# A change to a kernel

A Trainium2 kernel in Tile for eight cores. Each change is traced through the code before it is run; then its result is given, and at the end why.

## The inputs

From the reference program:

~~~python
kernel_name = 'mk_flamingo_gated_d1_seqx_r4_3bbf6c'
~~~

The reference program's inputs, by name, type and shape, before any split over the cores:

~~~text
x: bfloat16 [16, 256, 256]
ctx_1024: bfloat16 [16, 256, 256]
g_xattn: bfloat16 [1]
g_ffn: bfloat16 [1]
L0_xattn_Wq: bfloat16 [256, 256]
L0_xattn_bq: bfloat16 [256]
L0_xattn_Wk: bfloat16 [256, 256]
L0_xattn_bk: bfloat16 [256]
L0_xattn_Wv: bfloat16 [256, 256]
L0_xattn_bv: bfloat16 [256]
L0_xattn_Wo: bfloat16 [256, 256]
L0_xattn_bo: bfloat16 [256]
L0_ffn_w_router: bfloat16 [256, 8]
L0_ffn_w1: bfloat16 [8, 256, 512]
L0_ffn_w3: bfloat16 [8, 256, 512]
L0_ffn_w2: bfloat16 [8, 512, 256]
L0_ffn_ws1: bfloat16 [256, 512]
L0_ffn_ws3: bfloat16 [256, 512]
L0_ffn_ws2: bfloat16 [512, 256]
~~~

## The kernel

This version passes the check below.

~~~python
from concourse import mybir
import concourse.bass as bass
dt = mybir.dt
AF = mybir.ActivationFunctionType
ALU = mybir.AluOpType
AX = mybir.AxisListType
BF, F32 = dt.bfloat16, dt.float32
CAP = 128.0
UNSAFE_SQ = 1.0
def input_shard_spec():
    ax = ("core_a", "core_b", "hbm")
    return {"x": (ax, None, None), "ctx_1024": (ax, None, None)}
def kernel(tc, ins, outs):
    nc = tc.nc
    x, ctx, out = ins["x"], ins["ctx_1024"], outs[0]
    w = {k[3:]: v for k, v in ins.items() if k.startswith("L0_")}
    with (
        tc.sbuf_pool(name="cst", bufs=1) as C,
        tc.sbuf_pool(name="wk", bufs=3) as W,
        tc.psum_pool(name="ps2", bufs=2) as P2,
        tc.psum_pool(name="ps3", bufs=3) as P3,
        tc.psum_pool(name="ps1", bufs=1) as P1,
    ):
        ones = C.tile([128, 128], BF, name="ones")
        nc.vector.memset(ones[:], 1.0)
        zrow = C.tile([128, 512], BF, name="zrow")
        nc.vector.memset(zrow[:], 0.0)
        ident = C.tile([128, 128], BF, name="ident")
        nc.gpsimd.affine_select(out=ident[:], in_=ones[:], compare_op=ALU.is_equal, fill=0.0, base=0,
                                pattern=[[-1, 128]], channel_multiplier=1)
        mhalf = C.tile([128, 2], F32, name="mhalf")
        nc.vector.memset(mhalf[:], -0.5)
        wn = {nm: C.tile([128, 2, 256], BF, name=nm + "_n") for nm in ("Wk", "Wq", "Wv", "Wo")}
        x_sb = C.tile([128, 2, 2, 256], BF, name="x_sb")
        c_sb = C.tile([128, 2, 2, 256], BF, name="c_sb")
        def ldw(eng, nm):
            eng.dma_start(out=wn[nm][:], in_=w["xattn_" + nm][:, :].rearrange("(t p) d -> p t d", p=128))
        def ldc(eng, b):
            eng.dma_start(out=c_sb[:, b], in_=ctx[b].rearrange("(t p) d -> p t d", p=128))
        def ldx(eng, g):
            eng.dma_start(out=x_sb[:, g], in_=x[:, g * 128:(g + 1) * 128, :].rearrange("b p d -> p b d"))
        bqr = C.tile([1, 256], BF, name="bqr")
        bvb = C.tile([128, 256], BF, name="bvb")
        bob = C.tile([128, 256], BF, name="bob")
        gx = C.tile([128, 2], BF, name="gx")
        wr = C.tile([128, 2, 8], BF, name="wr")
        ldx(nc.sync, 0)
        ldc(nc.scalar, 0)
        ldw(nc.sync, "Wk")
        ldw(nc.scalar, "Wq")
        warm = C.tile([128, 2], F32, name="warm")
        nc.scalar.activation(warm[:], mhalf[:], AF.Exp)
        nc.sync.dma_start(out=bqr[:], in_=w["xattn_bq"][None, :])
        ldw(nc.sync, "Wv")
        nc.sync.dma_start(out=bvb[:], in_=w["xattn_bv"][None, :].to_broadcast([128, 256]))
        ldc(nc.sync, 1)
        ldx(nc.sync, 1)
        nc.sync.dma_start(out=gx[:, 0:1], in_=ins["g_xattn"][None, :].to_broadcast([128, 1]))
        nc.sync.dma_start(out=gx[:, 1:2], in_=ins["g_ffn"][None, :].to_broadcast([128, 1]))
        ldw(nc.sync, "Wo")
        nc.sync.dma_start(out=bob[:], in_=w["xattn_bo"][None, :].to_broadcast([128, 256]))
        nc.sync.dma_start(out=wr[:], in_=w["ffn_w_router"][:, :].rearrange("(k p) e -> p k e", p=128))
        ws1 = C.tile([128, 2, 512], BF, name="ws1")
        ws3 = C.tile([128, 2, 512], BF, name="ws3")
        ws2 = C.tile([128, 4, 256], BF, name="ws2")
        nc.sync.dma_start(out=ws1[:], in_=w["ffn_ws1"][:, :].rearrange("(k p) h -> p k h", p=128))
        nc.sync.dma_start(out=ws3[:], in_=w["ffn_ws3"][:, :].rearrange("(k p) h -> p k h", p=128))
        nc.sync.dma_start(out=ws2[:], in_=w["ffn_ws2"][:, :].rearrange("(k p) d -> p k d", p=128))
        w1 = C.tile([128, 8, 2, 512], BF, name="w1")
        w3 = C.tile([128, 8, 2, 512], BF, name="w3")
        w2 = C.tile([128, 8, 4, 256], BF, name="w2")
        for e in range(8):
            nc.sync.dma_start(out=w1[:, e], in_=w["ffn_w1"][e].rearrange("(k p) h -> p k h", p=128))
            nc.sync.dma_start(out=w3[:, e], in_=w["ffn_w3"][e].rearrange("(k p) h -> p k h", p=128))
            nc.sync.dma_start(out=w2[:, e], in_=w["ffn_w2"][e].rearrange("(k p) d -> p k d", p=128))
        pm = P1.tile([128, 512], F32, name="pm", tag="o")
        def warm_pe(n, cols=512):
            for _ in range(n):
                nc.tensor.matmul(pm[:, 0:cols], ones[:], zrow[:, 0:cols], start=True, stop=True)
        warm_pe(6)
        V = C.tile([128, 2, 2, 16, 17], BF, name="V")
        nc.gpsimd.memset(V[:, :, :, :, 16:17], 1.0)
        hb = C.tile([128, 8], BF, name="hb")
        with nc.allow_low_precision("sums of zeros and a single one"):
            nc.vector.tensor_reduce(hb[:], ident[:].rearrange("p (j d) -> p j d", d=16), axis=AX.X, op=ALU.add)
        mcol = C.tile([128, 2], F32, name="mcol")
        nc.vector.tensor_reduce(mcol[:], hb[:].rearrange("p (i r) -> p r i", r=2), axis=AX.X, op=ALU.add)
        ltri = C.tile([128, 128], BF, name="ltri")
        nc.gpsimd.affine_select(out=ltri[:], in_=ones[:], compare_op=ALU.is_gt, fill=0.0, base=0,
                                pattern=[[1, 128]], channel_multiplier=-1)
        iota1 = C.tile([128, 128], BF, name="iota1")
        nc.gpsimd.iota(iota1[:], pattern=[[1, 128]], base=1, channel_multiplier=0, allow_small_or_imprecise_dtypes=True)
        bcol = C.tile([128, 2], F32, name="bcol")
        tg = C.tile([128, 2], F32, name="tg")
        def tr(dst, src):
            nc.tensor.transpose(dst, src, ident[:])
        def copy(eng, dst, src):
            if eng == "a":
                nc.scalar.copy(dst, src)
            else:
                nc.vector.tensor_copy(dst, src)
        def wT(nm, eng, scale=None, P=P3, tag="m"):
            t = C.tile([128, 2, 256], BF, name=nm + "_T")
            pt = P.tile([128, 2, 2, 128], BF, name="pt", tag=tag)
            for k in range(2):
                for r in range(2):
                    tr(pt[:, k, r, :], wn[nm][:, r, k * 128:(k + 1) * 128])
            if scale is not None:
                nc.vector.tensor_scalar(t[:], pt[:].rearrange("p k r f -> p k (r f)"), scale, None, ALU.mult)
            else:
                copy(eng, t[:], pt[:].rearrange("p k r f -> p k (r f)"))
            return t
        def transT(srcs, dst, eng):
            pt = P3.tile([128, 2, 2, 128], BF, name="pt", tag="m")
            for i, s in enumerate(srcs):
                for k in range(2):
                    tr(pt[:, k, i, :], s[:, k * 128:(k + 1) * 128])
            copy(eng, dst, pt[:].rearrange("p k r f -> p k (r f)"))
        def layernorm(src, dst, eng=None):
            n = src.shape[1]
            st = W.tile([128, n, 6], F32, name="st", tag="st")
            mv = W.tile([128, n, 2], F32, name="mv", tag="mv")
            for i in range(n):
                nc.vector.bn_stats(st[:, i, :], src[:, i, :])
                nc.vector.bn_aggr(mv[:, i, :], st[:, i, :])
            ve = W.tile([128, n], F32, name="ve", tag="ve")
            nc.vector.tensor_scalar(ve[:], mv[:, :, 1], 1e-5, None, ALU.add)
            rs = W.tile([128, n], F32, name="rs", tag="rs")
            nc.gpsimd.tensor_tensor(rs[:], ve[:], mhalf[:, 0:n], ALU.pow)
            for i in range(n):
                (eng or nc.vector).tensor_scalar(dst[:, i, :], src[:, i, :], mv[:, i, 0:1], rs[:, i:i + 1], ALU.subtract, ALU.mult)
        kT = C.tile([128, 2, 2, 256], BF, name="kT")
        qr = C.tile([128, 2, 2, 256], BF, name="qr")
        qT = C.tile([128, 2, 2, 2, 2, 128], BF, name="qT")
        xn = C.tile([128, 2, 2, 256], BF, name="xn")
        cT = C.tile([128, 2, 2, 256], BF, name="cT")
        xnT = C.tile([128, 2, 2, 256], BF, name="xnT")
        def kproj(b, h, eng):
            pp = P3.tile([128, 256], F32, name="pp", tag="m")
            for k in range(2):
                nc.tensor.matmul(pp[:], wkT[:, k, h * 128:(h + 1) * 128], cT[:, b, k, :], start=k == 0, stop=k == 1)
            copy(eng, kT[:, b, h], pp[:])
        def vproj(b):
            pp = P3.tile([128, 2, 256], F32, name="pp", tag="m")
            for t in range(2):
                for k in range(2):
                    nc.tensor.matmul(pp[:, t, :], cT[:, b, k, t * 128:(t + 1) * 128], wvT[:, k, :], start=k == 0, stop=k == 1)
            for t in range(2):
                nc.vector.tensor_tensor(V[:, b, t, :, 0:16], pp[:, t].rearrange("p (h d) -> p h d", d=16),
                                        bvb[:].rearrange("p (h d) -> p h d", d=16), ALU.add)
        def xtrans(g, bs, eng):
            n = len(bs)
            pt = P3.tile([128, 2, n * 128], BF, name="pt", tag="m")
            for i, b in enumerate(bs):
                for k in range(2):
                    tr(pt[:, k, i * 128:(i + 1) * 128], xn[:, g, b, k * 128:(k + 1) * 128])
            copy(eng, xnT[:, g, :, bs[0] * 128:(bs[0] + n) * 128], pt[:])
        def qproj(g, bs, h, eng):
            n = len(bs) * 128
            cols = slice(bs[0] * 128, bs[0] * 128 + n)
            pp = P3.tile([128, n], F32, name="pp", tag="m")
            for k in range(2):
                nc.tensor.matmul(pp[:], wqT[:, k, h * 128:(h + 1) * 128], xnT[:, g, k, cols], start=k == 0, stop=k == 1)
            if eng == "a":
                nc.scalar.activation(qr[:, g, h, cols], pp[:], AF.Identity, bias=bcol[:, h:h + 1])
            else:
                nc.vector.tensor_scalar(qr[:, g, h, cols], pp[:], bcol[:, h:h + 1], None, ALU.add)
            for par in range(2):
                nc.vector.tensor_scalar(qT[:, g, par, h].rearrange("p b t -> p (b t)")[:, cols], qr[:, g, h, cols],
                                        mcol[:, par:par + 1], None, ALU.mult)
        x2 = C.tile([128, 2, 2, 256], F32, name="x2")
        xb = C.tile([128, 2, 2, 256], F32, name="xb")
        xn2 = C.tile([128, 2, 2, 256], BF, name="xn2")
        xn2T = C.tile([128, 2, 2, 256], BF, name="xn2T")
        pos, pTs = {}, {}
        def S(j):
            g, b, h, ip = j // 8, (j // 4) % 2, (j // 2) % 2, 2 * (j % 2)
            ps = P2.tile([128, 2, 2, 2, 128], F32, name="ps", tag="s")
            for kc in range(2):
                for i in range(2):
                    r = 32 * (ip + i)
                    nc.tensor.matmul(ps[:, i, kc], kT[r:r + 32, b, h, kc * 128:(kc + 1) * 128],
                                     qT[r:r + 32, g, :, h, b, :], start=True, stop=True)
            pT = W.tile([128, 2, 2, 2, 128], BF, name="pT", tag="pT", bufs=4)
            nc.scalar.activation(pT[:], ps[:], AF.Exp, scale=0.25)
            pTs[j] = pT
        def PV(j):
            b, h, ip = (j // 4) % 2, (j // 2) % 2, 2 * (j % 2)
            if j % 4 == 0:
                pos[j // 4] = P1.tile([128, 16, 17], F32, name="po", tag="o")
            po, pT = pos[j // 4], pTs[j]
            for i in range(2):
                for par in range(2):
                    hd = h * 8 + 2 * (ip + i) + par
                    for kc in range(2):
                        nc.tensor.matmul(po[:, hd, :], pT[:, i, kc, par, :], V[:, b, kc, hd, :], start=kc == 0, stop=kc == 1)
        ons, oTs = {}, {}
        def norm(u):
            po = pos[u]
            rec = W.tile([128, 16], F32, name="rec", tag="rec")
            nc.vector.reciprocal(rec[:], po[:, :, 16])
            on = W.tile([128, 256], BF, name="on", tag="on")
            nc.vector.tensor_tensor(on[:].rearrange("p (h d) -> p h d", d=16), po[:, :, 0:16],
                                    rec[:].unsqueeze(2).to_broadcast([128, 16, 16]), ALU.mult)
            ons[u] = on
        def post1a(u):
            g, b = u // 2, u % 2
            on = ons[u]
            pt = P3.tile([128, 256], BF, name="pt", tag="m")
            for k in range(2):
                tr(pt[:, k * 128:(k + 1) * 128], on[:, k * 128:(k + 1) * 128])
            oT = W.tile([128, 256], BF, name="oT", tag="oT")
            nc.vector.tensor_copy(oT[:], pt[:])
            oTs[u] = oT
        def post1b(u):
            g, b = u // 2, u % 2
            oT = oTs[u]
            pw = P3.tile([128, 256], F32, name="pw", tag="m")
            for k in range(2):
                nc.tensor.matmul(pw[:], oT[:, k * 128:(k + 1) * 128], woT[:, k, :], start=k == 0, stop=k == 1)
            nc.vector.tensor_tensor(x2[:, g, b, :], pw[:], xb[:, g, b, :], ALU.add)
            layernorm(x2[:, g, b:b + 1, :], xn2[:, g, b:b + 1, :])
        lgs = [C.tile([128, 2, 8], F32, name=f"lg{g}") for g in range(2)]
        def post2(u):
            g, b = u // 2, u % 2
            pt2 = P3.tile([128, 2, 128], BF, name="pt2", tag="m")
            for k in range(2):
                tr(pt2[:, k, :], xn2[:, g, b, k * 128:(k + 1) * 128])
            nc.vector.tensor_copy(xn2T[:, g, :, b * 128:(b + 1) * 128], pt2[:])
            pl = P3.tile([128, 8], F32, name="pl", tag="m")
            for k in range(2):
                nc.tensor.matmul(pl[:], xn2T[:, g, k, b * 128:(b + 1) * 128], wr[:, k, :], start=k == 0, stop=k == 1)
            nc.vector.tensor_copy(lgs[g][:, b, :], pl[:])
        M = C.tile([128, 2, 2, 8], BF, name="M")
        cwb = C.tile([128, 2, 2, 8], BF, name="cwb")
        rks = [C.tile([128, 2, 8], F32, name=f"rk{g}") for g in range(2)]
        cw2 = C.tile([128, 2, 2, 8], F32, name="cw2")
        csort = C.tile([128, 2, 8], F32, name="csort")
        ctop = C.tile([128, 2, 8], F32, name="ctop")
        code = C.tile([1, 2], dt.int32, name="code")
        codes = [None, None]
        frac8 = C.tile([128, 8], F32, name="frac8")
        nc.gpsimd.iota(frac8[:], pattern=[[1, 8]], base=0, channel_multiplier=0, allow_small_or_imprecise_dtypes=True)
        unsafe = C.tile([1, 1], F32, name="unsafe")
        def bounds():
            sqk = C.tile([128, 2, 2, 256], BF, name="sqk")
            sqq = C.tile([128, 2, 2, 256], BF, name="sqq")
            for b in range(2):
                nc.gpsimd.tensor_tensor(sqk[:, b], kT[:, b], kT[:, b], ALU.mult)
            for g in range(2):
                nc.gpsimd.tensor_tensor(sqq[:, g], qr[:, g], qr[:, g], ALU.mult)
            pb = P3.tile([128, 2, 8, 8], F32, name="pb", tag="m")
            for i, sq in enumerate((sqk, sqq)):
                for j in range(8):
                    nc.tensor.matmul(pb[:, i, j, :], sq[:, j // 4, (j // 2) % 2, (j % 2) * 128:(j % 2 + 1) * 128], hb[:], start=True, stop=True)
            mk = W.tile([128, 2], BF, name="mk", tag="mk")
            nc.vector.tensor_reduce(mk[:], pb[:].rearrange("p i j h -> p i (j h)"), axis=AX.X, op=ALU.max)
            pk = P3.tile([1, 2, 128], F32, name="pk", tag="m")
            for i in range(2):
                nc.tensor.matmul(pk[:, i, :], mk[:, i:i + 1], ident[:], start=True, stop=True)
            kk = W.tile([1, 2], F32, name="kk", tag="kk")
            nc.vector.tensor_reduce(kk[:], pk[:], axis=AX.X, op=ALU.max)
            nc.vector.tensor_scalar(unsafe[:], kk[:, 0:1], kk[:, 1:2], UNSAFE_SQ, ALU.mult, ALU.is_gt)
            nc.vector.tensor_scalar(unsafe[:], unsafe[:], 4.0, None, ALU.mult)
        def flags(g):
            pn = P3.tile([128, 8], F32, name="pn", tag="m")
            for b in range(2):
                nc.tensor.matmul(pn[:], ones[:], M[:, g, b, :], start=b == 0, stop=b == 1)
            nc.vector.scalar_tensor_tensor(csort[:, g], frac8[:], 1.0 / 16.0, pn[:], ALU.mult, ALU.add)
            cf = W.tile([1, 9], F32, name="cf", tag="cf")
            nc.vector.tensor_scalar(cf[:, 0:8], csort[0:1, g], CAP + 0.75, None, ALU.is_gt)
            nc.vector.tensor_copy(cf[:, 8:9], unsafe[:])
            cs = W.tile([1, 1], F32, name="cs", tag="cs")
            nc.vector.tensor_reduce(cs[:], cf[:], axis=AX.X, op=ALU.add)
            nc.vector.tensor_copy(code[:, g:g + 1], cs[:])
            codes[g] = nc.values_load(code[0:1, g:g + 1], min_val=0, max_val=12)
        def overflow(g, i):
            nc.vector.max(ctop[:, g], csort[:, g])
            sel = W.tile([128, 8], F32, name="sel", tag="sel")
            nc.vector.tensor_scalar(sel[:], csort[:, g], ctop[:, g, i:i + 1], None, ALU.is_equal)
            tmp = W.tile([128, 2, 8], F32, name="tmp", tag="tmp")
            ei = W.tile([128, 1], F32, name="ei", tag="ei")
            nc.vector.tensor_tensor(tmp[:, 0], sel[:], frac8[:], ALU.mult)
            nc.vector.tensor_reduce(ei[:], tmp[:, 0], axis=AX.X, op=ALU.add)
            eint = W.tile([1, 1], dt.int32, name="eint", tag="eint")
            nc.vector.tensor_copy(eint[:], ei[0:1, :])
            e = nc.tensor.value_load(eint[0:1, 0:1], min_val=0, max_val=7)
            rki = W.tile([128, 2], F32, name="rki", tag="rki")
            cwi = W.tile([128, 2], BF, name="cwi", tag="cwi")
            for src, dst in ((rks[g][:], rki), (cwb[:, g], cwi)):
                nc.vector.tensor_tensor(tmp[:], src, sel[:].unsqueeze(1).to_broadcast([128, 2, 8]), ALU.mult)
                with nc.allow_low_precision("one nonzero term"):
                    nc.vector.tensor_reduce(dst[:], tmp[:], axis=AX.X, op=ALU.add)
            G = W.tile([128, 2, 128], BF, name="Go", tag="Go", bufs=1)
            for t in range(2):
                nc.vector.tensor_scalar(G[:, t], iota1[:], CAP, rki[:, t:t + 1], ALU.add, ALU.is_equal)
            px = P3.tile([128, 2, 128], F32, name="pxo", tag="m")
            for k in range(2):
                for t in range(2):
                    nc.tensor.matmul(px[:, k], xn2[:, g, t, k * 128:(k + 1) * 128], G[:, t], start=t == 0, stop=t == 1)
            xo = W.tile([128, 2, 128], BF, name="xo", tag="xo", bufs=1)
            nc.vector.tensor_copy(xo[:], px[:])
            pc = P3.tile([128, 1], F32, name="pco", tag="m")
            for t in range(2):
                nc.tensor.matmul(pc[:], G[:, t], cwi[:, t:t + 1], start=t == 0, stop=t == 1)
            cs = W.tile([128, 1], F32, name="cso", tag="cso")
            nc.vector.tensor_scalar(cs[:], pc[:], tg3[:, 2:3], None, ALU.mult)
            pg = P3.tile([128, 2, 128], BF, name="pgo", tag="m")
            for t in range(2):
                tr(pg[:, t], G[:, t])
            gt = W.tile([128, 2, 128], BF, name="gto", tag="gto", bufs=1)
            nc.vector.tensor_copy(gt[:], pg[:])
            p = P2.tile([128, 2, 4, 128], F32, name="p", tag="s")
            for wi, wt in enumerate((w1, w3)):
                wf = wt[:].rearrange("p e k h -> p (e k h)")
                for c in range(4):
                    for k in range(2):
                        nc.tensor.matmul(p[:, wi, c], wf[:, bass.ds(e * 1024 + (k * 512 + c * 128), 128)], xo[:, k],
                                         start=k == 0, stop=k == 1)
            h = W.tile([128, 4, 128], BF, name="h", tag="h")
            act_mul(h[:], p[:, 0], p[:, 1], [128, 4, 128], False, None)
            py = P3.tile([128, 256], F32, name="py", tag="m")
            wf = w2[:].rearrange("p e c d -> p (e c d)")
            for c in range(4):
                nc.tensor.matmul(py[:], h[:, c], wf[:, bass.ds(e * 1024 + c * 256, 256)], start=c == 0, stop=c == 3)
            ys = W.tile([128, 256], BF, name="ys", tag="ys")
            nc.vector.tensor_scalar(ys[:], py[:], cs[:], None, ALU.mult)
            for t in range(2):
                nc.tensor.matmul(accs[g][:, t, :], gt[:, t], ys[:], start=False, stop=True, skip_group_check=True)
        def redo(g):
            for b in range(2):
                po = P3.tile([128, 16, 17], F32, name="po", tag="m")
                for hd in range(16):
                    h, i, par = hd // 8, (hd % 8) // 2, hd % 2
                    ps = P2.tile([128, 256], F32, name="psq", tag="s")
                    nc.tensor.matmul(ps[:], qT[32 * i:32 * i + 32, g, par, h, b, :], kT[32 * i:32 * i + 32, b, h, :], start=True, stop=True)
                    mx = W.tile([128, 1], F32, name="mx", tag="mx")
                    nc.vector.tensor_reduce(mx[:], ps[:], axis=AX.X, op=ALU.max)
                    nc.vector.tensor_scalar(mx[:], mx[:], -0.25, None, ALU.mult)
                    pe = W.tile([128, 256], BF, name="pe", tag="on")
                    nc.scalar.activation(pe[:], ps[:], AF.Exp, bias=mx[:], scale=0.25)
                    pt = P3.tile([128, 2, 128], BF, name="pt", tag="m")
                    for k in range(2):
                        tr(pt[:, k], pe[:, k * 128:(k + 1) * 128])
                    pT = W.tile([128, 2, 128], BF, name="pTr", tag="oT")
                    nc.vector.tensor_copy(pT[:], pt[:])
                    for k in range(2):
                        nc.tensor.matmul(po[:, hd, :], pT[:, k], V[:, b, k, hd, :], start=k == 0, stop=k == 1)
                u = 2 * g + b
                pos[u] = po
                norm(u)
                post1a(u)
                post1b(u)
                post2(u)
            route(g)
            nc.vector.tensor_scalar(cw2[:, g], cwb[:, g], tg3[:, 2:3], None, ALU.mult)
            for cp in range(2):
                SG1(g, cp, False)
            SG2(g, accs[g])
            for e in range(8):
                hs = W.tile([128, 4, 256], BF, name="hs", tag="hs")
                for cp in range(2):
                    p = P2.tile([128, 2, 2, 256], F32, name="p", tag="s")
                    for wi, wt in enumerate((w1, w3)):
                        for ci in range(2):
                            c = cp * 2 + ci
                            for k in range(2):
                                nc.tensor.matmul(p[:, wi, ci, :], wt[:, e, k, c * 128:(c + 1) * 128], xn2T[:, g, k, :],
                                                 start=k == 0, stop=k == 1)
                    act_mul(hs[:, cp * 2:cp * 2 + 2, :], p[:, 0], p[:, 1], [128, 2, 256], False, None)
                for t in range(2):
                    py = P3.tile([128, 256], F32, name="py", tag="m")
                    for c in range(4):
                        nc.tensor.matmul(py[:], hs[:, c, t * 128:(t + 1) * 128], w2[:, e, c, :], start=c == 0, stop=c == 3)
                    nc.vector.scalar_tensor_tensor(x2[:, g, t, :], py[:], cw2[:, g, t, e:e + 1], x2[:, g, t, :], ALU.mult, ALU.add)
        def route(g):
            lg = lgs[g]
            m8 = W.tile([128, 2, 8], F32, name="m8", tag="m8")
            for b in range(2):
                nc.vector.max(m8[:, b, :], lg[:, b, :])
            nc.vector.tensor_tensor(M[:, g], lg[:], m8[:, :, 1:2].to_broadcast([128, 2, 8]), ALU.is_ge)
            pr = P3.tile([128, 2, 8], F32, name="pr", tag="m")
            nc.tensor.matmul(pr[:, 0, :], ltri[:], M[:, g, 0, :], start=True, stop=True)
            nc.tensor.matmul(pr[:, 1, :], ltri[:], M[:, g, 1, :], start=True, stop=False)
            nc.tensor.matmul(pr[:, 1, :], ones[:], M[:, g, 0, :], start=False, stop=True)
            df = W.tile([128, 2, 8], F32, name="df", tag="df")
            nc.vector.tensor_tensor(df[:], lg[:], m8[:, :, 0:1].to_broadcast([128, 2, 8]), ALU.subtract)
            ex = W.tile([128, 2, 8], F32, name="ex", tag="ex")
            nc.scalar.activation(ex[:], df[:], AF.Exp)
            rk = rks[g]
            nc.vector.scalar_tensor_tensor(rk[:], pr[:], 1.0, M[:, g], ALU.add, ALU.mult)
            sm = W.tile([128, 2], F32, name="sm", tag="sm")
            nc.vector.tensor_reduce(sm[:], ex[:], axis=AX.X, op=ALU.add)
            rc = W.tile([128, 2], F32, name="rc", tag="rc")
            nc.vector.reciprocal(rc[:], sm[:])
            nc.vector.tensor_tensor(ex[:], ex[:], M[:, g], ALU.mult)
            nc.vector.tensor_tensor(cwb[:, g], ex[:], rc[:].unsqueeze(2).to_broadcast([128, 2, 8]), ALU.mult)
        def act_mul(h_out, p1, p3, shape, tanh_form, scal):
            sl = W.tile(shape, BF, name="sl", tag="sl")
            if tanh_form:
                nc.scalar.activation(sl[:], p1, AF.Tanh, scale=0.5)
                u = W.tile(shape, BF, name="u", tag="u")
                nc.vector.scalar_tensor_tensor(u[:], sl[:], 1.0, p1, ALU.add, ALU.mult)
                sl = u
            else:
                nc.scalar.activation(sl[:], p1, AF.Silu)
            if scal is None:
                nc.vector.tensor_tensor(h_out, p3, sl[:], ALU.mult)
            else:
                nc.vector.scalar_tensor_tensor(h_out, p3, scal, sl[:], ALU.mult, ALU.mult)
        accs, hss = {}, {}
        def SG1(g, cp, tanh_form):
            if cp == 0:
                hss[g] = W.tile([128, 4, 256], BF, name="hs", tag="hs")
            hs = hss[g]
            p = P2.tile([128, 2, 2, 256], F32, name="p", tag="s")
            for wi, wt in enumerate((ws1, ws3)):
                for ci in range(2):
                    c = cp * 2 + ci
                    for k in range(2):
                        nc.tensor.matmul(p[:, wi, ci, :], wt[:, k, c * 128:(c + 1) * 128], xn2T[:, g, k, :],
                                         start=k == 0, stop=k == 1)
            act_mul(hs[:, cp * 2:cp * 2 + 2, :], p[:, 0], p[:, 1], [128, 2, 256], tanh_form, tg3[:, 1:2] if tanh_form else tg3[:, 0:1])
        def SG2(g, acc=None):
            if acc is None:
                acc = (P1 if g else P3).tile([128, 2, 256], F32, name="acc", tag="mo"[g])
                accs[g] = acc
            nc.tensor.matmul(acc[:].rearrange("p a b -> p (a b)"), zrow[0:1, 0:128], zrow[0:1, :], start=True, stop=False, skip_group_check=True)
            hs = hss[g]
            for t in range(2):
                for c in range(4):
                    nc.tensor.matmul(acc[:, t, :], hs[:, c, t * 128:(t + 1) * 128], ws2[:, c, :], start=False, stop=False,
                                     skip_group_check=True)
        Gs = [C.tile([128, 2, 8, 128], BF, name=f"G{g}") for g in range(2)]
        GTs = [C.tile([128, 8, 2, 128], BF, name=f"GT{g}") for g in range(2)]
        xgs = [C.tile([128, 2, 2, 512], BF, name=f"xg{g}") for g in range(2)]
        csls = [C.tile([128, 8], F32, name=f"csl{g}") for g in range(2)]
        def Gbuild(g, hf):
            for e in range(4 * hf, 4 * hf + 4):
                for t in range(2):
                    nc.vector.tensor_scalar(Gs[g][:, t, e, :], iota1[:], rks[g][:, t, e:e + 1], None, ALU.is_equal)
        def gather(g, hf):
            px = P2.tile([128, 2, 512], F32, name="px", tag="s")
            for k in range(2):
                for t in range(2):
                    nc.tensor.matmul(px[:, k, :], xn2[:, g, t, k * 128:(k + 1) * 128],
                                     Gs[g][:, t, 4 * hf:4 * hf + 4, :].rearrange("p e r -> p (e r)"), start=t == 0, stop=t == 1)
                copy("av"[k], xgs[g][:, hf, k], px[:, k])
        def gslot(g, ntanh):
            pc = P3.tile([128, 8], F32, name="pc", tag="m")
            for e in range(8):
                for t in range(2):
                    nc.tensor.matmul(pc[:, e:e + 1], Gs[g][:, t, e, :], cwb[:, g, t, e:e + 1], start=t == 0, stop=t == 1)
            if ntanh:
                nc.vector.tensor_scalar(csls[g][:, 0:ntanh], pc[:, 0:ntanh], tg3[:, 0:1], None, ALU.mult)
            nc.vector.tensor_scalar(csls[g][:, ntanh:8], pc[:, ntanh:8], tg3[:, 2:3], None, ALU.mult)
        def gtrans(g, hf, eng):
            pg = P3.tile([128, 4, 2, 128], BF, name="pg", tag="m")
            for e in range(4):
                for t in range(2):
                    tr(pg[:, e, t, :], Gs[g][:, t, 4 * hf + e, :])
            copy(eng, GTs[g][:, 4 * hf:4 * hf + 4], pg[:])
        hts, yss = {}, {}
        def G1(g, e, tanh_form):
            p = P2.tile([128, 2, 4, 128], F32, name="p", tag="s")
            for wi, wt in enumerate((w1[:, e], w3[:, e])):
                for c in range(4):
                    for k in range(2):
                        nc.tensor.matmul(p[:, wi, c, :], wt[:, k, c * 128:(c + 1) * 128],
                                         xgs[g][:, e // 4, k, (e % 4) * 128:(e % 4 + 1) * 128], start=k == 0, stop=k == 1)
            h = W.tile([128, 4, 128], BF, name="h", tag="h")
            act_mul(h[:], p[:, 0], p[:, 1], [128, 4, 128], tanh_form, None)
            hts[g, e] = h
        def G2(g, e):
            h = hts[g, e]
            py = P3.tile([128, 256], F32, name="py", tag="m")
            for c in range(4):
                nc.tensor.matmul(py[:], h[:, c, :], w2[:, e, c, :], start=c == 0, stop=c == 3)
            ys = W.tile([128, 256], BF, name="ys", tag="ys")
            nc.scalar.mul(ys[:], py[:], csls[g][:, e:e + 1])
            yss[g, e] = ys
        def SC(g, e):
            for t in range(2):
                nc.tensor.matmul(accs[g][:, t, :], GTs[g][:, e, t, :], yss[g, e][:], start=False, stop=e == 7 and t == 1, skip_group_check=True)
        mine = C.tile([128, 2, 2, 256], BF, name="mine")
        every = [C.tile([128, 8, 512], BF, name=f"every{g}") for g in range(2)]
        def finish(g):
            def total():
                nc.vector.tensor_tensor(mine[:, g], accs[g][:], x2[:, g], ALU.add)
            total()
            with tc.If(codes[g] > 0):
                with tc.If(codes[g] > 3) as c:
                    redo(g)
                with c.Else():
                    overflow(g, 0)
                    with tc.If(codes[g] > 1):
                        overflow(g, 1)
                        with tc.If(codes[g] > 2):
                            overflow(g, 2)
                total()
            with tc.collective(replica_groups=[list(range(8))], shared_outs=[every[g][:]], sems=1) as cc:
                (recv,) = cc.sems
                cc.remote_dma_broadcast_einops(every[g][:], mine[:, g].rearrange("p t d -> p (t d)"),
                                               remote_sem=recv, repeat="R p f -> S p R f")
                cc.wait_inc(recv, 16, acquire=[every[g][:]])
            for b in range(2):
                nc.sync.dma_start(out=out[:, g * 128:(g + 1) * 128, :].rearrange("(r b) p d -> b p r d", b=2)[b],
                                  in_=every[g][:].rearrange("p r (b d) -> b p r d", b=2)[b])
        transT([c_sb[:, 0, t, :] for t in range(2)], cT[:, 0], "a")
        layernorm(x_sb[:, 0, 0:1], xn[:, 0, 0:1])
        wkT = wT("Wk", "v")
        wqT = wT("Wq", "a", P=P2, tag="s")
        xtrans(0, (0,), "v")
        warm_pe(1, 128)
        for h in range(2):
            nc.tensor.matmul(pm[:, h:h + 1], bqr[:, h * 128:(h + 1) * 128], ones[0:1, 0:1], start=True, stop=True)
        nc.vector.tensor_copy(bcol[:], pm[:, 0:2])
        kproj(0, 0, "a")
        wvT = wT("Wv", "v", P=P2, tag="s")
        qproj(0, (0,), 0, "v")
        S(0)
        kproj(0, 1, "a")
        qproj(0, (0,), 1, "v")
        S(1)
        transT([c_sb[:, 1, t, :] for t in range(2)], cT[:, 1], "v")
        layernorm(x_sb[:, 0, 1:2], xn[:, 0, 1:2])
        vproj(0)
        S(2)
        xtrans(0, (1,), "v")
        PV(0)
        kproj(1, 0, "v")
        S(3)
        qproj(0, (1,), 0, "v")
        PV(1)
        kproj(1, 1, "v")
        qproj(0, (1,), 1, "v")
        S(4)
        PV(2)
        vproj(1)
        S(5)
        PV(3)
        norm(0)
        nc.scalar.activation(tg[:], gx[:], AF.Tanh)
        tg3 = C.tile([128, 3], F32, name="tg3")
        for i, s in enumerate((1.0 / 3.0, 1.0 / 6.0, 2.0 / 3.0)):
            nc.gpsimd.tensor_scalar(tg3[:, i:i + 1], tg[:, 1:2], s, None, ALU.mult)
        tbo = C.tile([128, 256], F32, name="tbo")
        nc.gpsimd.tensor_scalar(tbo[:], bob[:], tg[:, 0:1], None, ALU.mult)
        nc.gpsimd.tensor_tensor(xb[:, 0, 0, :], tbo[:], x_sb[:, 0, 0, :], ALU.add)
        woT = wT("Wo", "v", scale=tg[:, 0:1])
        S(6)
        PV(4)
        post1a(0)
        layernorm(x_sb[:, 1], xn[:, 1], nc.gpsimd)
        S(7)
        PV(5)
        post1b(0)
        for g, b in ((0, 1), (1, 0), (1, 1)):
            nc.gpsimd.tensor_tensor(xb[:, g, b, :], tbo[:], x_sb[:, g, b, :], ALU.add)
        xtrans(1, (0, 1), "v")
        PV(6)
        qproj(1, (0, 1), 0, "v")
        qproj(1, (0, 1), 1, "v")
        bounds()
        S(8)
        PV(7)
        norm(1)
        post2(0)
        S(9)
        PV(8)
        post1a(1)
        S(10)
        PV(9)
        post1b(1)
        S(11)
        PV(10)
        post2(1)
        S(12)
        PV(11)
        norm(2)
        route(0)
        SG1(0, 0, True)
        S(13)
        PV(12)
        post1a(2)
        Gbuild(0, 0)
        S(14)
        PV(13)
        post1b(2)
        SG1(0, 1, True)
        Gbuild(0, 1)
        flags(0)
        S(15)
        PV(14)
        post2(2)
        gather(0, 0)
        PV(15)
        norm(3)
        gather(0, 1)
        SG2(0)
        post1a(3)
        NT = 2
        G1(0, 0, True)
        post1b(3)
        gslot(0, NT)
        gtrans(0, 0, "a")
        G1(0, 1, True)
        G2(0, 0)
        post2(3)
        route(1)
        gtrans(0, 1, "a")
        G1(0, 2, NT > 2)
        G2(0, 1)
        SC(0, 0)
        Gbuild(1, 0)
        flags(1)
        for e in range(2, 8):
            if e < 7:
                G1(0, e + 1, False)
            else:
                SG1(1, 0, False)
            if e == 3:
                Gbuild(1, 1)
            G2(0, e)
            SC(0, e - 1)
            if e == 4:
                gather(1, 0)
            if e == 5:
                gather(1, 1)
            if e == 6:
                gslot(1, 0)
        SG1(1, 1, False)
        SC(0, 7)
        finish(0)
        gtrans(1, 0, "v")
        SG2(1)
        gtrans(1, 1, "v")
        G1(1, 0, False)
        for e in range(8):
            if e < 7:
                G1(1, e + 1, False)
            G2(1, e)
            if e > 0:
                SC(1, e - 1)
        SC(1, 7)
        finish(1)
~~~

## The check

Each version is built for the chip and then run in the instruction-level simulator with its race detector on. The run must end, and the outputs must be finite and agree with the reference within bounds. A version can fail by a data race, a semaphore race, a deadlock, NaN or inf, wrong values, a read of memory that it has not written, or a refusal by the build. The simulator fills memory that was never written with NaN and refuses most reads of bytes that still belong to an earlier tile. Tile gives a tile its slot at its first write; tiles of one tag take their slots in the order in which the code first writes them, while other ready work may be reordered; a deadlock over slots is found when the kernel is built.

## Change 1, to the kernel above

~~~diff
--- before.py
+++ after.py
@@ -60,15 +60,13 @@
         ldw(nc.sync, "Wo")
         nc.sync.dma_start(out=bob[:], in_=w["xattn_bo"][None, :].to_broadcast([128, 256]))
         nc.sync.dma_start(out=wr[:], in_=w["ffn_w_router"][:, :].rearrange("(k p) e -> p k e", p=128))
-        ws1 = C.tile([128, 2, 512], BF, name="ws1")
-        ws3 = C.tile([128, 2, 512], BF, name="ws3")
-        ws2 = C.tile([128, 4, 256], BF, name="ws2")
-        nc.sync.dma_start(out=ws1[:], in_=w["ffn_ws1"][:, :].rearrange("(k p) h -> p k h", p=128))
-        nc.sync.dma_start(out=ws3[:], in_=w["ffn_ws3"][:, :].rearrange("(k p) h -> p k h", p=128))
-        nc.sync.dma_start(out=ws2[:], in_=w["ffn_ws2"][:, :].rearrange("(k p) d -> p k d", p=128))
-        w1 = C.tile([128, 8, 2, 512], BF, name="w1")
-        w3 = C.tile([128, 8, 2, 512], BF, name="w3")
-        w2 = C.tile([128, 8, 4, 256], BF, name="w2")
+        w1 = C.tile([128, 9, 2, 512], BF, name="w1")
+        w3 = C.tile([128, 9, 2, 512], BF, name="w3")
+        w2 = C.tile([128, 9, 4, 256], BF, name="w2")
+        ws1, ws3, ws2 = w1[:, 8], w3[:, 8], w2[:, 8]
+        nc.sync.dma_start(out=ws1, in_=w["ffn_ws1"][:, :].rearrange("(k p) h -> p k h", p=128))
+        nc.sync.dma_start(out=ws3, in_=w["ffn_ws3"][:, :].rearrange("(k p) h -> p k h", p=128))
+        nc.sync.dma_start(out=ws2, in_=w["ffn_ws2"][:, :].rearrange("(k p) d -> p k d", p=128))
         for e in range(8):
             nc.sync.dma_start(out=w1[:, e], in_=w["ffn_w1"][e].rearrange("(k p) h -> p k h", p=128))
             nc.sync.dma_start(out=w3[:, e], in_=w["ffn_w3"][e].rearrange("(k p) h -> p k h", p=128))
@@ -234,9 +232,10 @@
         M = C.tile([128, 2, 2, 8], BF, name="M")
         cwb = C.tile([128, 2, 2, 8], BF, name="cwb")
         rks = [C.tile([128, 2, 8], F32, name=f"rk{g}") for g in range(2)]
-        cw2 = C.tile([128, 2, 2, 8], F32, name="cw2")
+        cw2 = C.tile([128, 2, 9], F32, name="cw2")
+        onr = C.tile([128, 2, 256], BF, name="onr")
         csort = C.tile([128, 2, 8], F32, name="csort")
-        ctop = C.tile([128, 2, 8], F32, name="ctop")
+        ctop = C.tile([128, 2, 16], F32, name="ctop")
         code = C.tile([1, 2], dt.int32, name="code")
         codes = [None, None]
         frac8 = C.tile([128, 8], F32, name="frac8")
@@ -275,9 +274,8 @@
             nc.vector.tensor_copy(code[:, g:g + 1], cs[:])
             codes[g] = nc.values_load(code[0:1, g:g + 1], min_val=0, max_val=12)
         def overflow(g, i):
-            nc.vector.max(ctop[:, g], csort[:, g])
             sel = W.tile([128, 8], F32, name="sel", tag="sel")
-            nc.vector.tensor_scalar(sel[:], csort[:, g], ctop[:, g, i:i + 1], None, ALU.is_equal)
+            nc.vector.tensor_scalar(sel[:], csort[:, g], ctop[:, g, bass.ds(i, 1)], None, ALU.is_equal)
             tmp = W.tile([128, 2, 8], F32, name="tmp", tag="tmp")
             ei = W.tile([128, 1], F32, name="ei", tag="ei")
             nc.vector.tensor_tensor(tmp[:, 0], sel[:], frac8[:], ALU.mult)
@@ -328,51 +326,69 @@
             for t in range(2):
                 nc.tensor.matmul(accs[g][:, t, :], gt[:, t], ys[:], start=False, stop=True, skip_group_check=True)
         def redo(g):
+            kf, qf = kT[:].rearrange("p b h t -> p (b h t)"), qT[:, g].rearrange("p r h b t -> p (r h b t)")
+            vf, of = V[:].rearrange("p b k h d -> p (b k h d)"), onr[:].rearrange("p b d -> p (b d)")
             for b in range(2):
-                po = P3.tile([128, 16, 17], F32, name="po", tag="m")
-                for hd in range(16):
-                    h, i, par = hd // 8, (hd % 8) // 2, hd % 2
-                    ps = P2.tile([128, 256], F32, name="psq", tag="s")
-                    nc.tensor.matmul(ps[:], qT[32 * i:32 * i + 32, g, par, h, b, :], kT[32 * i:32 * i + 32, b, h, :], start=True, stop=True)
-                    mx = W.tile([128, 1], F32, name="mx", tag="mx")
-                    nc.vector.tensor_reduce(mx[:], ps[:], axis=AX.X, op=ALU.max)
-                    nc.vector.tensor_scalar(mx[:], mx[:], -0.25, None, ALU.mult)
-                    pe = W.tile([128, 256], BF, name="pe", tag="on")
-                    nc.scalar.activation(pe[:], ps[:], AF.Exp, bias=mx[:], scale=0.25)
-                    pt = P3.tile([128, 2, 128], BF, name="pt", tag="m")
+                pma = P3.tile([128, 256], F32, name="pma", tag="m")
+                pmb = P3.tile([128, 2, 128], BF, name="pmb", tag="m")
+                with tc.For_i(0, 2) as h:
+                    po = P2.tile([128, 8, 17], F32, name="pr", tag="s")
+                    kh = W.tile([128, 256], BF, name="kh", tag="kh", bufs=1)
+                    qh = W.tile([128, 2, 128], BF, name="qh", tag="qh", bufs=1)
+                    vh = W.tile([128, 2, 8, 17], BF, name="vh", tag="vh", bufs=1)
+                    nc.vector.tensor_copy(kh[:], kf[:, bass.ds(h * 256 + b * 512, 256)])
+                    for par in range(2):
+                        nc.vector.tensor_copy(qh[:, par], qf[:, bass.ds(h * 256 + (par * 512 + b * 128), 128)])
                     for k in range(2):
-                        tr(pt[:, k], pe[:, k * 128:(k + 1) * 128])
-                    pT = W.tile([128, 2, 128], BF, name="pTr", tag="oT")
-                    nc.vector.tensor_copy(pT[:], pt[:])
-                    for k in range(2):
-                        nc.tensor.matmul(po[:, hd, :], pT[:, k], V[:, b, k, hd, :], start=k == 0, stop=k == 1)
+                        nc.vector.tensor_copy(vh[:, k].rearrange("p j d -> p (j d)"), vf[:, bass.ds(h * 136 + (b * 2 + k) * 272, 136)])
+                    for j in range(8):
+                        r, par = 32 * (j // 2), j % 2
+                        ps, pt = pma, pmb
+                        nc.tensor.matmul(ps[:], qh[r:r + 32, par], kh[r:r + 32], start=True, stop=True)
+                        mx = W.tile([128, 1], F32, name="mx", tag="mx")
+                        nc.vector.tensor_reduce(mx[:], ps[:], axis=AX.X, op=ALU.max)
+                        nc.vector.tensor_scalar(mx[:], mx[:], -0.25, None, ALU.mult)
+                        pe = W.tile([128, 256], BF, name="pe", tag="on")
+                        nc.scalar.activation(pe[:], ps[:], AF.Exp, bias=mx[:], scale=0.25)
+                        for k in range(2):
+                            tr(pt[:, k], pe[:, k * 128:(k + 1) * 128])
+                        pT = W.tile([128, 2, 128], BF, name="pTr", tag="oT")
+                        nc.vector.tensor_copy(pT[:], pt[:])
+                        for k in range(2):
+                            nc.tensor.matmul(po[:, j, :], pT[:, k], vh[:, k, j], start=k == 0, stop=k == 1)
+                    rec = W.tile([128, 8], F32, name="rec", tag="rec")
+                    nc.vector.reciprocal(rec[:], po[:, :, 16])
+                    nc.vector.tensor_tensor(of[:, bass.ds(h * 128 + b * 256, 128)].rearrange("p (h d) -> p h d", d=16), po[:, :, 0:16],
+                                            rec[:].unsqueeze(2).to_broadcast([128, 8, 16]), ALU.mult)
+            for b in range(2):
                 u = 2 * g + b
-                pos[u] = po
-                norm(u)
+                ons[u] = onr[:, b]
                 post1a(u)
                 post1b(u)
                 post2(u)
             route(g)
-            nc.vector.tensor_scalar(cw2[:, g], cwb[:, g], tg3[:, 2:3], None, ALU.mult)
-            for cp in range(2):
-                SG1(g, cp, False)
-            SG2(g, accs[g])
-            for e in range(8):
+            nc.vector.tensor_scalar(cw2[:, :, 0:8], cwb[:, g], tg3[:, 2:3], None, ALU.mult)
+            nc.vector.tensor_copy(cw2[:, :, 8:9], tg3[:, 0:1].unsqueeze(1).to_broadcast([128, 2, 1]))
+            w1f, w3f = (wt[:].rearrange("p e k h -> p (e k h)") for wt in (w1, w3))
+            w2f, cwf = w2[:].rearrange("p e c d -> p (e c d)"), cw2[:].rearrange("p t e -> p (t e)")
+            py2 = P3.tile([128, 2, 256], F32, name="py2", tag="m")
+            with tc.For_i(0, 9) as e:
                 hs = W.tile([128, 4, 256], BF, name="hs", tag="hs")
                 for cp in range(2):
                     p = P2.tile([128, 2, 2, 256], F32, name="p", tag="s")
-                    for wi, wt in enumerate((w1, w3)):
+                    for wi, wf in enumerate((w1f, w3f)):
                         for ci in range(2):
                             c = cp * 2 + ci
                             for k in range(2):
-                                nc.tensor.matmul(p[:, wi, ci, :], wt[:, e, k, c * 128:(c + 1) * 128], xn2T[:, g, k, :],
+                                nc.tensor.matmul(p[:, wi, ci, :], wf[:, bass.ds(e * 1024 + (k * 512 + c * 128), 128)], xn2T[:, g, k, :],
                                                  start=k == 0, stop=k == 1)
                     act_mul(hs[:, cp * 2:cp * 2 + 2, :], p[:, 0], p[:, 1], [128, 2, 256], False, None)
                 for t in range(2):
-                    py = P3.tile([128, 256], F32, name="py", tag="m")
+                    py = py2[:, t]
                     for c in range(4):
-                        nc.tensor.matmul(py[:], hs[:, c, t * 128:(t + 1) * 128], w2[:, e, c, :], start=c == 0, stop=c == 3)
-                    nc.vector.scalar_tensor_tensor(x2[:, g, t, :], py[:], cw2[:, g, t, e:e + 1], x2[:, g, t, :], ALU.mult, ALU.add)
+                        nc.tensor.matmul(py, hs[:, c, t * 128:(t + 1) * 128], w2f[:, bass.ds(e * 1024 + c * 256, 256)], start=c == 0, stop=c == 3)
+                    nc.vector.scalar_tensor_tensor(x2[:, g, t, :], py, cwf[:, bass.ds(e + t * 9, 1)], x2[:, g, t, :], ALU.mult, ALU.add)
+            nc.vector.tensor_copy(mine[:, g], x2[:, g])
         def route(g):
             lg = lgs[g]
             m8 = W.tile([128, 2, 8], F32, name="m8", tag="m8")
@@ -492,12 +508,10 @@
                 with tc.If(codes[g] > 3) as c:
                     redo(g)
                 with c.Else():
-                    overflow(g, 0)
-                    with tc.If(codes[g] > 1):
-                        overflow(g, 1)
-                        with tc.If(codes[g] > 2):
-                            overflow(g, 2)
-                total()
+                    nc.vector.max(ctop[:, g, 0:8], csort[:, g])
+                    with tc.For_i(0, codes[g]) as i:
+                        overflow(g, i)
+                    total()
             with tc.collective(replica_groups=[list(range(8))], shared_outs=[every[g][:]], sems=1) as cc:
                 (recv,) = cc.sems
                 cc.remote_dma_broadcast_einops(every[g][:], mine[:, g].rearrange("p t d -> p (t d)"),
~~~

### Trace

1. The hunks in order.
 - Weights: `ws1`, `ws3`, `ws2` become slot 8 of `w1`, `w3`, `w2`, now 9 deep. The three DMAs are kept.
 - Scratch: `cw2` becomes [128,2,9] and loses its group axis. `onr` [128,2,256] BF is new. `ctop` widens to 16 per group.
 - `overflow`: the `max` into `ctop` leaves, and `i` becomes a runtime index.
 - `redo` attention: `For_i(0, 2)` over `h`; new W tags `kh`, `qh`, `vh`; `pma`, `pmb` in P3 tag "m"; `po` in P2 tag "s"; normalised result in `onr`.
 - `redo` experts: `For_i(0, 9)`, with the shared expert as trip 8, `py2` in P3, and a final copy into `mine`.
 - `finish`: `For_i(0, codes[g])` around `overflow`; the second `total()` only in the Else.

2. Weight views. `w1[:, 8]` is [128,2,512] and `w2[:, 8]` is [128,4,256], the shapes of the old tiles. `SG1` indexes `wt[:, k, c * 128:(c + 1) * 128]` and `SG2` indexes `ws2[:, c, :]`; both work on the views. Expert loads fill slots 0..7 and the shared DMAs fill slot 8, so all nine are written before any read. SBUF for weights is unchanged: three tiles grow by 2 KiB each and three of 2 KiB go. Other growth is about 2.6 KiB (`onr` 1024, `kh` 512, `qh` 512, `vh` 544 bytes, little else). Among the larger tiles are 54 KiB of weights, 16 KiB of `every`, 16 KiB of `Gs`/`GTs` and 8 KiB of `xgs`, of the roughly 208 KiB usable.

3. Does the redo path matter at run time? `UNSAFE_SQ = 1.0` compares a product of squared norms with 1, a low bar, so code 4 or more is plausible and `redo` has to be correct, not only buildable.

4. Flat offsets in the `h` loop.
 - `kT` is [128, b, h, 256], so (b,h) starts at b*512 + h*256, as `kf` uses. At b=1, h=1 it is 768..1024, the end.
 - `qT[:, g]` is (par, h, b, t), so the start is par*512 + h*256 + b*128. The last is 512+256+128 = 896, ending at 1024.
 - `V` is (b, k, 16, 17): (b*2+k)*272 + h*136. The last is 816+136 = 952, ending at 1088 = 2*2*16*17.
 - `of` is h*128 + b*256, last 384..512.
 All are in bounds and select the same heads as the old `hd // 8`. Head j uses rows 32*(j//2) and parity j%2, equal to the old i and par for `hd = 8h + j`.

5. PSUM writes in the inner loop. Suspicion: `pma` is one bank written by row tiles r=0,0,32,32,...,96,96, and the Trainium skill (PSUM page) says two TensorE writes from different row tiles into one bank × quadrant collide. At j=1 the matmul (r=0) fills `ps`; `reduce_max` and then Exp read it. The j=2 matmul (r=32) overwrites the same bytes, so it waits for Exp of j=1, which waited for that matmul's completion. The read-after-write and write-after-read chain leaves no two row tiles in flight on `pma`. For `pmb`, the two transposes use all 128 rows, and j+1's wait for the copy to `pT`. Closed by `nc.scalar.activation(pe[:], ps[:], ...)`.

6. Accumulation bits in `po`. Column groups j run as start (k=0), then k=1, before the next j. A later start clears bits of the bank but no data, and earlier groups are finished. All eight groups are written before `reciprocal` reads `po[:, :, 16]`, whose value column is the ones column copied into `vh`.

7. Slots. P3 has three one-bank slots. In `finish(0)`, `acc` of group 0 sits in tag "m" and remains live, because the Else's `total()` reads it later in program order. `pma` and `pmb` take the other two; nothing else in the `h` loop takes tag "m". `po` takes one of two P2 slots. Is there a wait cycle at b=1? The new `pma` follows the old one's last reader, which lies in the finished loop. After that, `post1a` (pt), `post1b` (pw), `post2` (pt2, pl) and `route` (pr) each need one slot at a time, and two are free. `py2` is 2*256*4 = 2048 bytes, exactly one bank. For group 1, `acc` is in P1, so there is more room. In the expert loop `p` uses P2's two slots. `hs` has three slots, of which `hss[1]`, written by `SG1(1, ...)` before `finish(0)`, holds one; the loop needs one more.

8. PSUM tiles created outside a loop but first written inside (`pma`, `pmb`, `py2`). Is a value carried round the back edge? Every trip starts with a `start=True` matmul or a transpose and ends with the last reader, so no trip depends on the earlier content. The back edge drains and barriers all engines, so trip 1's first write comes after trip 0's reads. No read of an unwritten slot appears.

9. `onr` and the posts. Both halves for each b are written before `ons[u] = onr[:, b]`. `post1a` indexes `on[:, k * 128:(k + 1) * 128]`, which a [128,256] view allows. `post1b` rewrites `x2` from `pw + xb`, so the first pass's `x2` is discarded, as before.

10. Expert loop arithmetic. Trip e=0 reads `w1f` from k*512 + c*128; trip 8 starts at 8192, the shared slot, and ends at 9216 = 9*1024. `w2f` at e*1024 + c*256 ends at 9216 too. `cwf` at e + t*9 peaks at 17 of 18. The weight of trip 8 is `tg3[:, 0:1]`, tanh/3, which the old `SG1(g, cp, False)` applied to `hs`; scaling after the linear `ws2` product is equal up to rounding. Routed weights keep `tg3[:, 2:3]`.
 `py2[:, 1]` shares a bank with `py2[:, 0]`, which VectorE reads while TensorE could write. Both are one tile, so same-bank pairs of two engines are serialized. The t=1 start clears bits only after t=0's group is complete.
 `cw2` is shared by both groups, but `redo(1)` rewrites both parts of it first, after tracked reads.

11. `mine`. In `redo`, `x2` now holds residual plus all nine terms, and `tensor_copy(mine[:, g], x2[:, g])` replaces `total()`. `accs[g]` still holds the first pass's sum and must not be added; it is not, since `total()` moved to the Else. That is consistent with dropping `SG2(g, accs[g])`, which used to clear it.

12. `overflow` loop. In the Else, code is 1..3, so the trips are i=0..code-1, the same calls as the old nested Ifs. The `max` is computed once before the loop; `csort` is unchanged inside it. `ctop` has 16 columns, so a builder bound of i up to 11 from `max_val=12` stays inside the group, and only columns 0..2 are read, all written by `max`. `e` is loaded anew each trip and is at most 7. The `start=False` matmuls add onto set bits of the untouched `acc` bank.

13. Operands. `ctop[:, g, bass.ds(i, 1)]` and `cwf[:, bass.ds(e + t * 9, 1)]` are per-partition scalars at a runtime address on VectorE. The passing code uses runtime addresses for TensorE operands only. Alignment holds (4-byte elements). The Trainium skill does not say whether a scalar operand's address may come from a register, so some refusal risk remains. Runtime slices as VectorE tensor inputs and as the `of` output are plain SBUF patterns. The only new BF16 outputs are copies and a multiply, not reductions.

14. Weighing. No index, slot, bank or value fault was found. The riskiest new access is `cwf[:, bass.ds(e + t * 9, 1)]`, in bounds by step 10 and written by the two `cw2` lines; its only open point is the register-addressed scalar. Next is the reuse of `pma`, closed by the Exp read. The forecast is a pass, with a build refusal as the main alternative.

Verdict before the run: it passes the check (chance of passing: 75 in 100).

### Result

The version passed the check.

## Why change 1 passed

A near version deadlocked:

~~~text
concourse.bass_interp.DeadlockException: Deadlock detected!
Tile pt_1331 (needed by I-1303, BassTileLoopBlock from kernel.py::332) is waiting for a slot of tag 'm' of pool 'ps3' (bufs=3); only 1 of that tag's slots is held (by acc_865), but this control-flow block can't start until as many are free as its body uses.
If the tiles on a line above must be live at the same time, raise bufs= for their tag or give some of them another tag.
Core 0 deadlocked waiting for tile slot pt_1331 (space=PSUM, bytes=262144, tag=Some("m_ps3_104")) in instruction I-1303
[cut]
~~~

From that version to this one:

~~~diff
--- before.py
+++ after.py
@@ -330,6 +330,8 @@
             vf, of = V[:].rearrange("p b k h d -> p (b k h d)"), onr[:].rearrange("p b d -> p (b d)")
             for b in range(2):
+                pma = P3.tile([128, 256], F32, name="pma", tag="m")
+                pmb = P3.tile([128, 2, 128], BF, name="pmb", tag="m")
                 with tc.For_i(0, 2) as h:
-                    po = P3.tile([128, 8, 17], F32, name="pr", tag="m")
+                    po = P2.tile([128, 8, 17], F32, name="pr", tag="s")
                     kh = W.tile([128, 256], BF, name="kh", tag="kh", bufs=1)
                     qh = W.tile([128, 2, 128], BF, name="qh", tag="qh", bufs=1)
@@ -342,5 +344,5 @@
                     for j in range(8):
                         r, par = 32 * (j // 2), j % 2
-                        ps = P2.tile([128, 256], F32, name="psq", tag="s")
+                        ps, pt = pma, pmb
                         nc.tensor.matmul(ps[:], qh[r:r + 32, par], kh[r:r + 32], start=True, stop=True)
                         mx = W.tile([128, 1], F32, name="mx", tag="mx")
@@ -349,5 +351,4 @@
                         pe = W.tile([128, 256], BF, name="pe", tag="on")
                         nc.scalar.activation(pe[:], ps[:], AF.Exp, bias=mx[:], scale=0.25)
-                        pt = P3.tile([128, 2, 128], BF, name="pt", tag="m")
                         for k in range(2):
                             tr(pt[:, k], pe[:, k * 128:(k + 1) * 128])
@@ -371,4 +372,5 @@
             w1f, w3f = (wt[:].rearrange("p e k h -> p (e k h)") for wt in (w1, w3))
             w2f, cwf = w2[:].rearrange("p e c d -> p (e c d)"), cw2[:].rearrange("p t e -> p (t e)")
+            py2 = P3.tile([128, 2, 256], F32, name="py2", tag="m")
             with tc.For_i(0, 9) as e:
                 hs = W.tile([128, 4, 256], BF, name="hs", tag="hs")
@@ -383,8 +385,8 @@
                     act_mul(hs[:, cp * 2:cp * 2 + 2, :], p[:, 0], p[:, 1], [128, 2, 256], False, None)
                 for t in range(2):
-                    py = P3.tile([128, 256], F32, name="py", tag="m")
+                    py = py2[:, t]
                     for c in range(4):
-                        nc.tensor.matmul(py[:], hs[:, c, t * 128:(t + 1) * 128], w2f[:, bass.ds(e * 1024 + c * 256, 256)], start=c == 0, stop=c == 3)
-                    nc.vector.scalar_tensor_tensor(x2[:, g, t, :], py[:], cwf[:, bass.ds(e + t * 9, 1)], x2[:, g, t, :], ALU.mult, ALU.add)
+                        nc.tensor.matmul(py, hs[:, c, t * 128:(t + 1) * 128], w2f[:, bass.ds(e * 1024 + c * 256, 256)], start=c == 0, stop=c == 3)
+                    nc.vector.scalar_tensor_tensor(x2[:, g, t, :], py, cwf[:, bass.ds(e + t * 9, 1)], x2[:, g, t, :], ALU.mult, ALU.add)
             nc.vector.tensor_copy(mine[:, g], x2[:, g])
         def route(g):
~~~

The riskiest place is the slot demand of the new `For_i` blocks on tag "m" of `ps3` (bufs=3). By the message, a control-flow block "can't start until as many are free as its body uses". In `finish(0)` the slot of `acc` (P3 when g is 0) stays held, because `total()` in the Else and `overflow` still use `accs[g]`. Two slots remain.

The near version first wrote `po` and `pt` inside the `h` loop, both under tag "m", `pt` once for each of eight unrolled `j`. Its message shows just one slot held, by acc_865, and the loop block still waiting for pt_1331. So the body's demand exceeded two. The message does not print how that demand is counted. The passing version's `For_i(0, codes[g])` body writes four "m" tiles in `overflow` (`px`, `pc`, `pg`, `py`) while `acc` is held, and it builds; there the held `acc` is itself a tile that the body uses.

Here `pma = P3.tile(...)` and `pmb = P3.tile(...)` stand before the loop, `ps, pt = pma, pmb` reuses them, and `po = P2.tile([128, 8, 17], F32, name="pr", tag="s")` moves to the other pool. The loop body then makes no new "m" tile on any pass of `j`. It first writes just `pma` and `pmb`, which fit the two free slots. `py2` does the same for the expert loop. Reuse across `j` is ordered by data: the next score matmul waits for Exp to have read `ps`, the next transpose for the copy into `pT`.

On a chip. No chip run of this version is shown, and a pass in the simulator leaves that open.

The trace in hindsight. The forecast was right. Step 7 decided it: it counted `acc`, `pma` and `pmb` as the three slots and saw that nothing else in the `h` loop takes tag "m". It did not state the message's rule that a block needs its body's slots free at its start.

Step 9 is true: "the first pass's `x2` is discarded, as before" holds, and "Both halves for each b are written before" holds because each b's `h` loop ends before `ons[u] = onr[:, b]`. Steps 7 and 12 leave out the four "m" tiles that `overflow` now writes inside a loop while `acc` is held.

Recounts agree: 1024, 1088 and 512 for the flat ends, 9216 for the weights, 2048 bytes for `py2`. The pass settles step 13's doubt for the build: register-addressed scalars were accepted. Whether the inputs made `redo` run is not shown, so its values are not settled by the pass.

To carry over. When unrolled code becomes a Tile loop, count per tag the PSUM slots that the loop body's own tiles need against those free while outer tiles stay live; tiles created before the loop and reused inside keep that demand down if data dependences order each reuse.
